# A change to a kernel

A Trainium2 kernel in Tile for eight cores. Each change is traced through the code before it is run; then its result is given, and at the end why.

## The inputs

From the reference program:

~~~python
kernel_name = 'mk_hybrid_d1_jaxref_r8_09f96b'
~~~

The reference program's inputs, by name, type and shape, before any split over the cores:

~~~text
L0_attn_a_x: bfloat16 [4, 256, 256]
L0_attn_a_w_dq: bfloat16 [192, 256]
L0_attn_a_w_uq: bfloat16 [256, 192]
L0_attn_a_w_dkv: bfloat16 [64, 256]
L0_attn_a_w_uk: bfloat16 [256, 64]
L0_attn_a_w_uv: bfloat16 [256, 64]
L0_attn_a_w_qr: bfloat16 [1024, 192]
L0_attn_a_w_kr: bfloat16 [1024, 256]
L0_attn_a_w_out: bfloat16 [256, 256]
L0_attn_b_Wq: bfloat16 [256, 256]
L0_attn_b_Wk: bfloat16 [256, 64]
L0_attn_b_Wv: bfloat16 [256, 64]
L0_attn_b_Wo: bfloat16 [256, 256]
L0_ffn_router_w: bfloat16 [8, 256]
L0_ffn_Wg: bfloat16 [8, 688, 256]
L0_ffn_Wu: bfloat16 [8, 688, 256]
L0_ffn_Wd: bfloat16 [8, 256, 688]
~~~

## The kernel

This version passes the check below. Parts that the changes do not touch are left out, as marked.

~~~python
import ml_dtypes
import numpy as np
import concourse.bass as bass
import concourse.tile as tile
from concourse import mybir
BF = mybir.dt.bfloat16
F32 = mybir.dt.float32
ACTF = mybir.ActivationFunctionType
ALU = mybir.AluOpType
AX = mybir.AxisListType
NEG = -1.0e30
P = 128
CAP = 64
def input_shard_spec():
    return {"L0_attn_a_x": (("core_a", "core_b"), None, None)}
def _tables():
    k = np.arange(P)
    tri = (k[None, :] >= k[:, None]).astype(np.float64)
    ident = np.eye(P)
    rot = np.zeros((P, P))
    for h in range(2):
        for d in range(32):
            rot[h * 64 + d + 32, h * 64 + d] = -1.0
            rot[h * 64 + d, h * 64 + d + 32] = 1.0
    inv = 1.0 / 10000.0 ** (np.arange(0, 64, 2) / 64.0)
    fr = np.arange(256)[:, None] * inv[None, :]
    cos = np.concatenate([np.cos(fr)] * 4, axis=1).T
    sin = np.concatenate([np.sin(fr)] * 4, axis=1).T
    iota = np.tile(np.arange(1, CAP + 1.0)[None, :], (P, 1))
    const = np.concatenate([ident, rot, tri, cos, sin, iota], axis=1)
    madd = np.concatenate([np.zeros((P, P)), np.where(tri.T > 0, 0.0, NEG), np.full((P, P), NEG)], axis=1)
    invb = 1.0 / 10000.0 ** (np.arange(4) / 4.0)
    fb = np.arange(256)[:, None] * invb[None, :]
    cb = np.repeat(np.cos(fb), 2, axis=1)
    sb = np.repeat(np.sin(fb), 2, axis=1)
    sb[:, 0::2] *= -1.0
    hv = np.repeat(np.arange(2.0), P)[:, None]
    rb = np.concatenate([cb, sb, hv], axis=1).reshape(2, P, 17).transpose(1, 0, 2).reshape(P, 34)
    return const, madd, rb
def kernel(tc: tile.TileContext, ins: dict, outs: list) -> None:
    nc = tc.nc
    bf = ml_dtypes.bfloat16
    E = mybir.EngineType
    const_n, madd_n, rb_n = _tables()
    c_const = nc.inline_tensor(const_n.astype(bf), name="c_const")
    c_madd = nc.inline_tensor(madd_n.astype(bf), name="c_madd")
    c_rb = nc.inline_tensor(rb_n.astype(np.float32), name="c_rb")
    x = ins["L0_attn_a_x"][:, :, :].flatten_outer_dims()
    W = {k.replace("L0_", ""): (v[:, :] if len(v.shape) == 2 else v[:, :, :]) for k, v in ins.items()}
    from contextlib import ExitStack
    with ExitStack() as es:
        cp = es.enter_context(tc.sbuf_pool(name="cp", bufs=1))
        wk = es.enter_context(tc.sbuf_pool(name="wk", bufs=2))
        pu = es.enter_context(tc.psum_pool(name="pu", bufs=3))
        psm = es.enter_context(tc.psum_pool(name="psm", bufs=2))
        def U(name):
            return pu.tile([P, 2, 512], F32, name=name, tag="u")
        def S(shape, name, dt=F32):
            return psm.tile(shape, dt, name=name, tag="s")
        def sb(shape, name, dt=BF):
            return cp.tile(shape, dt, name=name)
        es.enter_context(tc.manual_schedule(engines={E.PE, E.Activation, E.DVE, E.Pool}))
        xt = sb([P, 2, 256], "xt")
        nc.sync.dma_start(out=xt[:], in_=x.rearrange("(b p) c -> p b c", p=128))
        const = sb([P, 896 + CAP], "const")
        nc.scalar.dma_start(out=const[:, 0:128], in_=c_const[:, 0:128])
        ident = const[:, 0:128]
        rotp = const[:, 128:256]
        tri = const[:, 256:384]
        rope = const[:, 384:896].rearrange("p (a t) -> p a t", a=2)
# ... lines 71 to 85 left out
        mhalf = sb([P, 2], "mhalf", F32)
        nc.gpsimd.memset(mhalf[:], -0.5)
        ones = sb([P, 1], "ones")
        nc.gpsimd.memset(ones[:], 1.0)
        cqT = sb([P, 2, 128], "cqT")
        nc.gpsimd.memset(cqT[0:64, 1, :], 0.0)
        ckvT = sb([65, 256], "ckvT")
        nc.gpsimd.memset(ckvT[64:65, :], 1.0)
        wuk_p = sb([65, 2, 2, 4, 16], "wuk_p")
        nc.gpsimd.memset(wuk_p[64:65], 0.0)
        wuv_x = sb([65, 16, 17], "wuv_x")
        nc.gpsimd.memset(wuv_x[:, :, 16:17], 0.0)
        nc.gpsimd.memset(wuv_x[64:65], 0.0)
        nc.gpsimd.memset(wuv_x[64:65, :, 16:17], 1.0)
        qn = sb([P, 2, 4, 4, 32], "qn")
        kn = sb([P, 2, 8, 32], "kn")
        vb = sb([P, 2, 8, 9], "vb")
        junk = sb([P, 2], "junk")
        nc.scalar.activation(junk[:, 0:1], ones[:], ACTF.Exp)
        vpid = nc.vector.partition_id()
        half = nc.vector.snap(vpid % 2)
        peer = nc.vector.snap(
            nc.s_assert_within(
                vpid + 1 - (vpid % 2) * 2,
                0,
                7,
                skip_runtime_bounds_check_because="vpid is 0..7 and its pair differs in bit 0",
            )
        )
        h128 = half * 128
        m128 = 128 - half * 128
        zeros = sb([P, 512], "zeros")
        nc.vector.memset(zeros[:], 0.0)
        wuq_p = sb([P, 2, 8, 2, 64], "wuq_p")
        nc.vector.memset(wuq_p[:], 0.0)
        wd5n = sb([P, 8, 2, 128], "wd5n")
        nc.vector.memset(wd5n[:, :, :, 0:80], 0.0)
# ... lines 123 to 129 left out
        for e0 in (0, 4):
            rs_ = slice(e0 * 688, (e0 + 4) * 688)
            nc.sync.dma_start_transpose(out=wgA[:, :, rs_], in_=Wg2[rs_, :])
            nc.sync.dma_start_transpose(out=wuA[:, :, rs_], in_=Wu2[rs_, :])
            step = 4 if e0 == 0 else 2
            for i in range(0, 4, step):
                rs_ = slice((e0 + i) * 256, (e0 + i + step) * 256)
                nc.sync.dma_start_transpose(out=wdA[:, :, rs_], in_=Wd2[rs_, 0:640])
        wg = [wgA[:, :, e * 688 : (e + 1) * 688] for e in range(8)]
        wu = [wuA[:, :, e * 688 : (e + 1) * 688] for e in range(8)]
        wd = [wdA[:, :, e * 256 : (e + 1) * 256] for e in range(8)]
        wqkv = sb([P, 2, 384], "wqkv")
        wob = sb([P, 2, 256], "wob")
        nc.sync.dma_start(out=wqkv[:, :, 256:320], in_=W["attn_b_Wk"].rearrange("(k p) c -> p k c", p=128))
        nc.sync.dma_start(out=wqkv[:, :, 320:384], in_=W["attn_b_Wv"].rearrange("(k p) c -> p k c", p=128))
        nc.sync.dma_start(out=wqkv[:, :, 0:256], in_=W["attn_b_Wq"].rearrange("(k p) c -> p k c", p=128))
        nc.sync.dma_start(out=wob[:], in_=W["attn_b_Wo"].rearrange("(k p) c -> p k c", p=128))
        madd = sb([P, 384], "madd")
        nc.sync.dma_start(out=madd[:], in_=c_madd[:, :])
        def warm(n, cols=512):
            u = U("warm")
            for _ in range(n):
                nc.tensor.matmul(u[:, 0, 0:cols], zeros[:, 0:128], zeros[:, 0:cols], start=True, stop=True)
        def layernorm(src, dst, n, nm):
            st = wk.tile([P, 2, 6], F32, name="st", tag="st")
            mv = wk.tile([P, 2, 2], F32, name="mv", tag="mv")
            rs = wk.tile([P, 2], F32, name="rs", tag="rs")
            for i in range(n):
                nc.vector.bn_stats(out=st[:, i, :], in_=src[:, i, :])
                nc.vector.bn_aggr(out=mv[:, i, :], in_=st[:, i, :])
            nc.vector.tensor_scalar(rs[:, 0:n], mv[:, 0:n, 1], 1e-5, None, op0=ALU.add)
            nc.gpsimd.tensor_tensor(rs[:, 0:n], rs[:, 0:n], mhalf[:, 0:n], op=ALU.pow)
            for i in range(n):
                nc.vector.tensor_scalar(
                    dst[:, i, :], src[:, i, :], mv[:, i, 0:1], rs[:, i : i + 1], op0=ALU.subtract, op1=ALU.mult
                )
        def softmax_ok(ok, o, nh, hd):
            nc.vector.tensor_scalar(ok, o[:, :, hd], 1e30, None, op0=ALU.is_le)
            nc.vector.scalar_tensor_tensor(ok, o[:, :, hd], 1e-20, ok, op0=ALU.is_ge, op1=ALU.mult)
        def not_all(ok, nh, nm):
            cnt = S([1, nh], "cnt")
            nc.tensor.matmul(cnt[:], ones[:], ok, start=True, stop=True)
            cs = wk.tile([1, 1], F32, name="cs", tag="cs")
            nc.vector.tensor_reduce(out=cs[:], in_=cnt[:], axis=AX.X, op=ALU.add)
            fl = sb([1, 1], "fl" + nm, mybir.dt.int32)
            nc.vector.tensor_scalar(fl[:], cs[:], nh * 128 - 0.5, None, op0=ALU.is_lt)
            return fl
        def load_flag(fl, engines=mybir.ALL_ENGINES):
            return nc.values_load(
                fl[0:1, 0:1],
                engines=engines,
                min_val=0,
                max_val=1,
                skip_runtime_bounds_check_because="a comparison gives 0 or 1",
            )
        def finish_attn(o, nh, hd, wT, xin, xout, ok=None):
            rc = wk.tile([P, nh], F32, name="rc", tag="rc")
            nc.vector.reciprocal(rc[:], o[:, :, hd])
            on = wk.tile([P, 256], BF, name="on", tag="on")
            nc.vector.tensor_tensor(
                on[:].rearrange("p (h d) -> p h d", d=hd),
                o[:, :, 0:hd],
                rc[:].unsqueeze(2).to_broadcast([P, nh, hd]),
                op=ALU.mult,
            )
            oT = wk.tile([P, 2, 128], BF, name="oT", tag="oT")
            if ok is not None:
                warm(2)
            t = U("tp")
            tv = t[:].rearrange("p a b -> p (a b)").bitcast(BF)[:, 0:256].rearrange("p (k t) -> p k t", k=2)
            for k in range(2):
                nc.tensor.transpose(tv[:, k, :], on[:, k * 128 : (k + 1) * 128], ident)
            nc.scalar.copy(oT[:], tv)
            if ok is not None:
                softmax_ok(ok, o, nh, hd)
                warm(1)
            y = U("y")[:, 0, 0:256]
            for k in range(2):
                nc.tensor.matmul(y, oT[:, k, :], wT[:, k, :], start=(k == 0), stop=(k == 1))
            nc.vector.tensor_tensor(xout, y, xin, op=ALU.add)
        def slow_head(s, scale, masks, vals, out):
            sm = wk.tile([P, 256], F32, name="sm", tag="sm")
            for b in range(2):
                bs = slice(b * 128, (b + 1) * 128)
                nc.vector.tensor_tensor(sm[:, bs], s[:, bs], masks[b], op=ALU.add)
            nm = wk.tile([P, 2], F32, name="nm", tag="nm")
            nc.vector.tensor_reduce(out=nm[:, 0:1], in_=sm[:], axis=AX.X, op=ALU.max, negate=True)
            nc.vector.tensor_scalar(nm[:, 1:2], nm[:, 0:1], scale, None, op0=ALU.mult)
            p = wk.tile([P, 2, 128], BF, name="p2", tag="p2")
            nc.scalar.activation(p[:].rearrange("p b t -> p (b t)"), sm[:], ACTF.Exp, bias=nm[:, 1:2], scale=scale)
            t = S([P, 2, 128], "tp2", BF)
            for b in range(2):
                nc.tensor.transpose(t[:, b, :], p[:, b, :], ident)
            pT = wk.tile([P, 2, 128], BF, name="pT2", tag="pT2")
            nc.vector.tensor_copy(pT[:], t[:])
            for b in range(2):
                nc.tensor.matmul(out, pT[:, b, :], vals[b], start=(b == 0), stop=(b == 1))
        wdT = sb([P, 2, 256], "wdT")
        xn = sb([P, 2, 256], "xn")
        xnT = sb([P, 2, 256], "xnT")
        xoT = sb([P, 2, 128], "xoT")
# ... lines 231 to 238 left out
        SC_A = float(1.0 / np.sqrt(80.0))
        pts = []
        def keys_mm(hf):
            u = U("k")
            uv = u[:].rearrange("p b (c t) -> p (b c) t", c=2)
            for i in range(4):
                c = hf * 4 + i
                for k in range(2):
                    nc.tensor.matmul(
                        uv[:, i, :], wkrT[:, k, c * 128 : (c + 1) * 128], xnT[:, k, :], start=(k == 0), stop=(k == 1)
                    )
            return uv
        def keys_out(hf, uv):
            for b in range(2):
                c0 = hf * 4 + b * 2
                nc.scalar.copy(km[:, c0 : c0 + 2, :], uv[:, 2 * b : 2 * b + 2, :])
        def keys_rope(hf):
            for b in range(2):
                c0 = hf * 4 + b * 2
                for a in range(2):
                    nc.vector.tensor_tensor(
                        kk[:, a, c0 : c0 + 2, :],
                        km[:, c0 : c0 + 2, :],
                        rope[:, a, :].unsqueeze(1).to_broadcast([P, 2, 256]),
                        op=ALU.mult,
                    )
        def queries_rope(b):
            for a in range(2):
                nc.vector.tensor_tensor(
                    qt[:, a, 4 * b : 4 * b + 4, :],
                    qm[:, 4 * b : 4 * b + 4, :],
                    rope[:, a, bass.ds(h128, 128)].unsqueeze(1).to_broadcast([P, 4, 128]),
                    op=ALU.mult,
                )
        def queries_turn(b):
            cs = slice(4 * b, 4 * b + 4)
            for a, rm, u, copy in (
                (0, rotp, U("qq")[:, 0, :], nc.vector.tensor_copy),
                (1, rotm[:], S([P, 512], "qq1")[:], nc.scalar.copy),
            ):
                nc.tensor.matmul(u, ident, qt[:, a, cs, :].rearrange("p c t -> p (c t)"), start=True, stop=False)
                nc.tensor.matmul(u, rm, qt[:, 1 - a, cs, :].rearrange("p c t -> p (c t)"), start=False, stop=True)
                copy(qq[:, a, cs, :], u.rearrange("p (c t) -> p c t", c=4))
        def content_queries(b, copy):
            u = U("qc")
            uv = u[:, 0, :].rearrange("p (c t) -> p c t", c=4)
            for i in range(4):
                for k in range(2):
                    nc.tensor.matmul(
                        uv[:, i, :],
                        wuq_p[:, k, 4 * b + i, :, :].rearrange("p g d -> p (g d)"),
                        cqT[:, k, :],
                        start=(k == 0),
                        stop=(k == 1),
                    )
            copy(qc[:, 4 * b : 4 * b + 4, :], uv)
        def mla_parts(c):
            return (
                (kk[:, 0, c, :], qq[:, 0, c, :]),
                (kk[:, 1, c, :], qq[:, 1, c, :]),
                (kc[:, c // 4, :], qc[:, c, :]),
            )
        def mla_mask(j):
            nc.vector.tensor_tensor(
                pts[j][:], pts[j][:], mmul[:, bass.ds(m128, 256)].unsqueeze(1).to_broadcast([P, 4, 256]), op=ALU.mult
            )
        def mla_scores_T(j, mask=True):
            u = U("st")
            for cc in range(2):
                for b in range(2):
                    col = (cc * 2 + b) * 128
                    for pi, (kp, qp) in enumerate(mla_parts(2 * j + cc)):
                        for hh in range(2):
                            rr = slice(64 * hh, 64 * hh + 64)
                            nc.tensor.matmul(
                                u[:, hh, col : col + 128],
                                kp[rr, b * 128 : (b + 1) * 128],
                                qp[rr, :],
                                start=(cc == 0 and b == 0 and pi == 0),
                                stop=(cc == 1 and b == 1 and pi == 2),
                            )
            pt = wk.tile([P, 4, 256], BF, name="pt", tag="pt", bufs=3)
            nc.scalar.activation(
                pt[:].rearrange("p a t -> p (a t)"), u[:].rearrange("p a t -> p (a t)"), ACTF.Exp, scale=SC_A
            )
            pts.append(pt)
            if mask:
                mla_mask(j)
        def mla_pv(j):
            for hh in range(2):
                for cc in range(2):
                    h = 4 * j + 2 * cc + hh
                    for b in range(2):
                        nc.tensor.matmul(
                            o[:, h, :],
                            pts[j][:, hh * 2 + cc, b * 128 : (b + 1) * 128],
                            va[:, b, h, :],
                            start=(b == 0),
                            stop=(b == 1),
                        )
        warm(6)
        t = S([P, 2, 256], "tp", BF)
        for k in range(2):
            for b in range(2):
                nc.tensor.transpose(
                    t[:, k, b * 96 : b * 96 + 96], wdq_n[:, b, k * 128 : (k + 1) * 128], ident[0:96, 0:96]
                )
            nc.tensor.transpose(t[:, k, 192:256], wdkv_n[:, k * 128 : (k + 1) * 128], ident[0:64, 0:64])
        warm(2)
        layernorm(xt, xn, 2, "a")
        wuk_n = sb([P, 2, 64], "wuk_n")
        nc.gpsimd.dma_start(out=wuk_n[:], in_=W["attn_a_w_uk"].rearrange("(b p) c -> p b c", p=128))
        wuv_n = sb([P, 2, 64], "wuv_n")
        nc.gpsimd.dma_start(out=wuv_n[:], in_=W["attn_a_w_uv"].rearrange("(b p) c -> p b c", p=128))
        rw_n = sb([8, 256], "rw_n")
        nc.gpsimd.dma_start(out=rw_n[:], in_=W["ffn_router_w"][:, :])
        rb = sb([P, 2, 17], "rb", F32)
        nc.gpsimd.dma_start(out=rb[:].rearrange("p a t -> p (a t)"), in_=c_rb[:, :])
        nc.gpsimd.dma_start(
            out=wd5n[:, :, :, 80:128], in_=W["ffn_Wd"].rearrange("e (b p) i -> p e b i", p=128)[:, :, :, 640:688]
        )
        nc.gpsimd.memset(qn[:], 0.0)
        nc.gpsimd.memset(kn[:], 0.0)
        nc.scalar.copy(wdT[:], t[:])
        t = S([P, 2, 2, 128], "tp", BF)
        for b in range(2):
            for k in range(2):
                nc.tensor.transpose(t[:, k, b, :], xn[:, b, k * 128 : (k + 1) * 128], ident)
        nc.scalar.copy(xnT[:], t[:].rearrange("p k b t -> p k (b t)"))
        nc.vector.tensor_copy(xoT[:], xnT[:, :, bass.ds(h128, 128)])
        rotm = sb([P, 128], "rotm")
        nc.vector.tensor_scalar(rotm[:], rotp, -1.0, None, op0=ALU.mult)
        mmul = sb([P, 384], "mmul")
        nc.vector.memset(mmul[:, 0:128], 1.0)
        nc.vector.tensor_copy(mmul[:, 128:256], tri)
        nc.vector.memset(mmul[:, 256:384], 0.0)
        warm(2)
        uk0 = keys_mm(0)
        t = S([P, 2, 128], "cq")
        for c in range(2):
            for k in range(2):
                nc.tensor.matmul(
                    t[:, c, :], wdT[:, k, c * 64 : c * 64 + 128], xoT[:, k, :], start=(k == 0), stop=(k == 1)
                )
        nc.vector.tensor_copy(cqT[:, 0, :], t[:, 0, :])
        nc.vector.tensor_copy(cqT[64:128, 1, :], t[64:128, 1, :])
        t = S([64, 256], "ckv")
        for k in range(2):
            nc.tensor.matmul(t[:], wdT[:, k, 192:256], xnT[:, k, :], start=(k == 0), stop=(k == 1))
        nc.vector.tensor_copy(ckvT[0:64, :], t[:])
        keys_out(0, uk0)
# ... lines 390 to 416 left out
        for g in range(2):
            nc.scalar.copy(wuk_p[0:64, :, g, :, :], tv[:, :, :, g, :])
        nc.scalar.copy(wuv_x[0:64, :, 0:16], t[:, 1, :].rearrange("p (h d) -> p h d", d=16))
        uk1 = keys_mm(1)
        keys_out(1, uk1)
        queries_turn(0)
        t = S([P, 2, 256], "kc")
        for s_ in range(2):
            nc.tensor.matmul(
                t[:, s_, :], wuk_p[:, s_, :, :, :].rearrange("p g a d -> p (g a d)"), ckvT[:], start=True, stop=True
            )
        nc.vector.tensor_copy(kc[:], t[:])
        content_queries(0, nc.scalar.copy)
        mla_scores_T(0, False)
        keys_rope(1)
        u = U("va")
        for b in range(2):
            nc.tensor.matmul(
                u[:, b, 0:272],
                ckvT[:, b * 128 : (b + 1) * 128],
                wuv_x[:].rearrange("p h d -> p (h d)"),
                start=True,
                stop=True,
            )
        nc.vector.tensor_copy(va[:].rearrange("p b h d -> p b (h d)"), u[:, :, 0:272])
# ... lines 442 to 446 left out
        mla_scores_T(2)
        mla_pv(0)
        mla_scores_T(3)
        mla_pv(1)
        mla_pv(2)
        mla_pv(3)
        xown = xt[:, bass.ds(half, 1), :].rearrange("p o c -> p (o c)")
        x1 = sb([P, 1, 256], "x1", F32)
        rwT = sb([P, 2, 8], "rwT")
        t = S([P, 2, 8], "tp", BF)
        for k in range(2):
            nc.tensor.transpose(t[:, k, :], rw_n[:, k * 128 : (k + 1) * 128], ident[0:8, 0:8])
        nc.scalar.copy(rwT[:], t[:])
        ok1 = sb([P, 24], "ok1")
        finish_attn(o, 16, 16, woT, xown, x1[:, 0, :], ok1[:, 0:16])
        def slow_mla():
            masks = [madd[:, bass.ds(m128 + b * 128, 128)] for b in range(2)]
            o2 = U("o2")[:, 0, 0:272].rearrange("p (h d) -> p h d", d=17)
            for s_ in range(2):
                with tc.For_i(0, 4, 1) as ci:
                    cd = bass.ds(ci + 4 * s_, 1)
                    qs = wk.tile([P, 3, 128], BF, name="qs", tag="qs")
                    ks = wk.tile([P, 2, 256], BF, name="ks", tag="ks")
                    for a in range(2):
                        nc.vector.tensor_copy(qs[:, a, :], qq[:, a, cd, :].rearrange("p o t -> p (o t)"))
                        nc.vector.tensor_copy(ks[:, a, :], kk[:, a, cd, :].rearrange("p o t -> p (o t)"))
                    nc.vector.tensor_copy(qs[:, 2, :], qc[:, cd, :].rearrange("p o t -> p (o t)"))
                    for hh in range(2):
                        rr = slice(64 * hh, 64 * hh + 64)
                        hd = bass.ds(ci * 2 + (8 * s_ + hh), 1)
                        s = U("s2")[:, 0, 0:256]
                        for a in range(3):
                            kp = ks[rr, a, :] if a < 2 else kc[rr, s_, :]
                            nc.tensor.matmul(s, qs[rr, a, :], kp, start=(a == 0), stop=(a == 2))
                        slow_head(
                            s,
                            SC_A,
                            masks,
                            [va[:, b, hd, :].rearrange("p o d -> p (o d)") for b in range(2)],
                            o2[:, hd, :].rearrange("p o d -> p (o d)"),
                        )
            finish_attn(o2, 16, 16, woT, xown, x1[:, 0, :])
        def center_T(xin, fast=True):
            st = wk.tile([P, 6], F32, name="st1", tag="st1")
            mv = wk.tile([P, 2], F32, name="mv1", tag="mv1")
            rs = wk.tile([P, 1], F32, name="rs1", tag="rs1")
            nc.vector.bn_stats(out=st[:], in_=xin[:, 0, :])
            nc.vector.bn_aggr(out=mv[:], in_=st[:])
            xc = wk.tile([P, 256], BF, name="xc", tag="xc")
            nc.vector.tensor_scalar(xc[:], xin[:, 0, :], mv[:, 0:1], None, op0=ALU.subtract)
            nc.gpsimd.tensor_scalar(rs[:], mv[:, 1:2], 1e-5, None, op0=ALU.add)
            nc.gpsimd.tensor_tensor(rs[:], rs[:], mhalf[:, 0:1], op=ALU.pow)
            xT = wk.tile([P, 2, 128], BF, name="xT", tag="xT")
            t = S([P, 2, 128], "tp", BF)
            for k in range(2):
                nc.tensor.transpose(t[:, k, :], xc[:, k * 128 : (k + 1) * 128], ident)
            if fast:
                warm(1)
            nc.vector.tensor_copy(xT[:], t[:])
            return xc, xT, rs
        def gates(lg, m8, sel, rs, nb, cm):
            nc.vector.tensor_tensor(nb[:], nb[:], rs[:], op=ALU.mult)
            th = wk.tile([P, 8], F32, name="th", tag="th")
            nc.scalar.activation(th[:], lg[:], ACTF.Tanh, bias=nb[:, 0:1], scale=rs[:, 0:1])
            nc.vector.tensor_scalar(th[:], th[:], 1.0, 0.5, op0=ALU.add, op1=ALU.mult)
            nc.vector.tensor_tensor(cm[:], th[:], sel[:], op=ALU.mult)
        def slow_moe(xin, acc):
# ... lines 514 to 517 left out
            xn1 = wk.tile([P, 256], BF, name="xn1", tag="xn1")
            nc.vector.tensor_scalar(xn1[:], xc[:], rs[:, 0:1], None, op0=ALU.mult)
            m8 = wk.tile([P, 8], F32, name="m8", tag="m8")
            nc.vector.max(m8[:], lg[:])
            sel = wk.tile([P, 8], BF, name="sel", tag="sel")
            nc.vector.tensor_scalar(sel[:], lg[:], m8[:, 1:2], None, op0=ALU.is_ge)
            nb = wk.tile([P, 1], F32, name="nb", tag="nb")
            nc.vector.tensor_scalar(nb[:], m8[:, 0:1], m8[:, 1:2], -0.5, op0=ALU.add, op1=ALU.mult)
            cm = wk.tile([P, 8], F32, name="cms", tag="cms")
            gates(lg, m8, sel, rs, nb, cm)
            xnT1 = wk.tile([P, 2, 128], BF, name="xnT1", tag="oT")
# ... lines 529 to 532 left out
            accf = wk.tile([P, 256], F32, name="accf", tag="sm")
            nc.vector.tensor_copy(accf[:], xin[:, 0, :])
            with tc.For_i(0, 8, 1) as ei:
                hd = []
                for hf in range(2):
# ... lines 538 to 550 left out
                    sg = wk.tile([P, 384], BF, name="sg", tag="sg")
                    nc.scalar.activation(sg[:], u[:, 0, 0:384], ACTF.Silu)
                    h = wk.tile([P, 6, CAP], BF, name="h", tag="h", bufs=7)
# ... lines 554 to 566 left out
                ysc = wk.tile([P, 256], F32, name="ysc", tag="ysc")
# ... lines 568 to 570 left out
        def moe(xin, acc, nm, ok, nh, slow_attention):
# ... lines 572 to 590 left out
            xn1 = wk.tile([P, 256], BF, name="xn1", tag="xn1")
            nc.vector.tensor_scalar(xn1[:], xc[:], rs[:, 0:1], None, op0=ALU.mult)
            m8 = wk.tile([P, 8], F32, name="m8", tag="m8")
            nc.vector.max(m8[:], lg[:])
            sel = wk.tile([P, 8], BF, name="sel", tag="sel")
# ... lines 596 to 599 left out
            nb = wk.tile([P, 1], F32, name="nb", tag="nb")
            nc.vector.tensor_scalar(nb[:], m8[:, 0:1], m8[:, 1:2], -0.5, op0=ALU.add, op1=ALU.mult)
            posm = wk.tile([P, 8], BF, name="posm", tag="posm")
            nc.vector.tensor_tensor(posm[:], pos[:], sel[:], op=ALU.mult)
            G = wk.tile([P, 8, CAP], BF, name="G", tag="G")
            xg = wk.tile([P, 8, 2, CAP], BF, name="xg", tag="xg")
            groups = ((0, 2), (2, 3), (5, 3))
            def one_hot(e0, n):
                nc.vector.tensor_tensor(
                    G[:, e0 : e0 + n, :],
                    iota.unsqueeze(1).to_broadcast([P, n, CAP]),
                    posm[:, e0 : e0 + n].unsqueeze(2).to_broadcast([P, n, CAP]),
                    op=ALU.is_equal,
                )
            def gather(e0, n):
                u = S([P, 2, n, CAP], "xg")
                for k in range(2):
                    nc.tensor.matmul(
                        u[:, k, :, :].rearrange("p e s -> p (e s)"),
                        xn1[:, k * 128 : (k + 1) * 128],
                        G[:, e0 : e0 + n, :].rearrange("p e s -> p (e s)"),
                        start=True,
                        stop=True,
                    )
                nc.scalar.copy(xg[:, e0 : e0 + n, :, :].rearrange("p e k s -> p k e s"), u[:])
            hs = {}
            ys = {}
            def gate_up(e, c_lo, c_hi, uu):
# ... lines 628 to 639 left out
                sg = wk.tile([P, n * CAP], BF, name="sg", tag="sg")
                nc.scalar.activation(sg[:], uu[:, 0, 0 : n * CAP], ACTF.Silu)
                h = wk.tile([P, n, CAP], BF, name="h", tag="h", bufs=7)
# ... lines 643 to 647 left out
            def down(p2, y):
                for c in range(6):
                    for i in range(2):
                        e = 2 * p2 + i
                        rhs = wd[e][:, c, :] if c < 5 else wd5[:, e, :]
                        nc.tensor.matmul(y[64 * i : 64 * i + 64, :], hs[e, c], rhs, start=(c == 0), stop=(c == 5))
                yb = wk.tile([P, 256], BF, name="yb", tag="yb")
                nc.scalar.copy(yb[:], y)
                ys[p2] = yb
            def combine(p2):
                nc.tensor.matmul(out, CT[:, p2, :], ys[p2][:], start=(p2 == 0), stop=(p2 == 3))
# ... lines 659 to 663 left out
            cm = wk.tile([P, 8], F32, name="cm", tag="cm")
            gates(lg, m8, sel, rs, nb, cm)
            nc.vector.tensor_scalar(ok[:, nh : nh + 8], posm[:], CAP + 0.5, None, op0=ALU.is_le)
            GC = wk.tile([P, 8, CAP], BF, name="GC", tag="GC")
# ... lines 668 to 675 left out
            CT = wk.tile([P, 4, 128], BF, name="CT", tag="CT")
# ... lines 677 to 700 left out
        moe(x1, x2, "m1", ok1, 16, slow_mla)
        nc.scalar.activation(junk[:, 1:2], x2[:, 0, 0:1], ACTF.Exp)
        kvo = sb([P, 136], "kvo")
        vo = kvo[:, 64:136].rearrange("p (h d) -> p h d", d=9)
        nc.vector.memset(vo[:, :, 8:9], 1.0)
        kva = sb([P, 8, 136], "kva")
        KT = sb([P, 2, 2, 128], "KT")
        qT = sb([P, 2, 4, 128], "qT")
        SC_B = float(1.0 / np.sqrt(8.0))
        rbh = rb[:, bass.ds(half, 1), :].rearrange("p o t -> p (o t)")
        halfcol = rbh[:, 16:17]
        def rope_b(src, n, nm):
            t1 = wk.tile([P, n, 8], F32, name="t1" + nm, tag="t1" + nm)
            tt = wk.tile([P, n, 4, 2], F32, name="tt" + nm, tag="tt" + nm)
            nc.vector.tensor_tensor(
                t1[:],
                src.rearrange("p (h d) -> p h d", d=8),
                ropeb[:, 0:8].unsqueeze(1).to_broadcast([P, n, 8]),
                op=ALU.mult,
            )
            qv4 = src.rearrange("p (h d two) -> p h d two", d=4, two=2)
            sv = ropeb[:, 8:16].rearrange("p (d two) -> p d two", two=2)
            for par in range(2):
                nc.vector.tensor_tensor(
                    tt[:, :, :, par],
                    qv4[:, :, :, 1 - par],
                    sv[:, :, par].unsqueeze(1).to_broadcast([P, n, 4]),
                    op=ALU.mult,
                )
            return t1[:], tt[:].rearrange("p h d two -> p h (d two)")
        def keys_T(b, copy):
            t = S([P, 2, 128], "tp", BF)
            for hf in range(2):
                nc.tensor.transpose(
                    t[:, hf, :], kn[:, b, hf * 4 : hf * 4 + 4, :].rearrange("p a b -> p (a b)"), ident
                )
            copy(KT[:, :, b, :], t[:])
        def queries_T(hf, copy):
            t1, tt = rope_b(q[:, hf * 128 : hf * 128 + 128], 16, "q")
            nc.vector.tensor_tensor(
                qn[:, hf, :, :, 0:8].rearrange("p j r d -> p r j d"),
                t1.rearrange("p (r j) d -> p r j d", j=4),
                tt.rearrange("p (r j) d -> p r j d", j=4),
                op=ALU.add,
            )
            t = S([P, 4, 128], "tp", BF)
            for j in range(4):
                nc.tensor.transpose(t[:, j, :], qn[:, hf, j, :, :].rearrange("p a b -> p (a b)"), ident)
            copy(qT[:, hf, :, :], t[:])
        units = [(b, hf, p2) for b in range(2) for hf in range(2) for p2 in range(2)]
        pts = {}
        def scores_T(n):
            b, hf, p2 = units[n]
            u = U("st")
            for i in range(2):
                r = 2 * p2 + i
                rr = slice(32 * r, 32 * r + 32)
                nc.tensor.matmul(
                    u[:, i, :],
                    KT[rr, hf, b, :],
                    qT[rr, hf, :, :].rearrange("p j t -> p (j t)"),
                    start=True,
                    stop=True,
                )
            pt = wk.tile([P, 8, 128], BF, name="pt", tag="pt", bufs=3)
            nc.scalar.activation(
                pt[:].rearrange("p a t -> p (a t)"), u[:].rearrange("p a t -> p (a t)"), ACTF.Exp, scale=SC_B
            )
            pts[n] = pt
        def mask_T(n):
            nc.vector.tensor_tensor(pts[n][:], pts[n][:], tri.unsqueeze(1).to_broadcast([P, 8, 128]), op=ALU.mult)
        def weigh(n):
            b, hf, p2 = units[n]
            for i in range(2):
                g = hf * 4 + 2 * p2 + i
                for j in range(4):
                    nc.tensor.matmul(
                        ob[:, g * 4 + j, :],
                        pts[n][:, i * 4 + j, :],
                        vb[:, b, g, :],
                        start=(n == 0 and i == 0 and j == 0),
                        stop=(n == 7 and i == 1 and j == 3),
                    )
        _, xT, rs = center_T(x2)
        kp = S([P, 64], "kp")
        for k in range(2):
            nc.tensor.matmul(kp[:], xT[:, k, :], wqkv[:, k, 256:320], start=(k == 0), stop=(k == 1))
        vp = S([P, 64], "vp")
        for k in range(2):
# ... lines 790 to 793 left out
        ropeb = wk.tile([P, 16], F32, name="ropeb", tag="ropeb")
        nc.vector.tensor_scalar(ropeb[:], rbh[:, 0:16], rs[:, 0:1], None, op0=ALU.mult)
        nc.scalar.mul(vo[:, :, 0:8], vp[:].rearrange("p (h d) -> p h d", d=8), rs[:, 0:1])
        t1, tt = rope_b(kp[:], 8, "k")
        nc.vector.tensor_tensor(kvo[:, 0:64].rearrange("p (h d) -> p h d", d=8), t1, tt, op=ALU.add)
        with tc.collective(replica_groups=[list(range(8))], shared_outs=[kva[:]], sems=1) as cc:
            (recv,) = cc.sems
            inc = cc.remote_dma_broadcast_einops(kva[:], kvo[:], remote_sem=recv, repeat="R p f -> S p R f")
            cc.wait_inc(recv, inc, acquire=[kva[:]])
        nc.vector.tensor_tensor(kn[:, 0, :, 0:8], t1, tt, op=ALU.add)
        keys_T(0, nc.scalar.copy)
        queries_T(0, nc.scalar.copy)
        ob = S([P, 32, 9], "ob")
        scores_T(0)
        scores_T(1)
        queries_T(1, nc.vector.tensor_copy)
        nc.vector.tensor_copy(vb[:, 0, :, :], vo)
        scores_T(2)
        scores_T(3)
        mask_T(0)
        weigh(0)
        kvp = kva[:, bass.ds(peer, 1), :].rearrange("p o f -> p (o f)")
        nc.vector.tensor_copy(kn[:, 1, :, 0:8], kvp[:, 0:64].rearrange("p (h d) -> p h d", d=8))
        keys_T(1, nc.vector.tensor_copy)
        nc.vector.tensor_tensor(
            vb[:, 1, :, :],
            kvp[:, 64:136].rearrange("p (h d) -> p h d", d=9),
            halfcol.unsqueeze(1).to_broadcast([P, 8, 9]),
            op=ALU.mult,
        )
        mask_T(1)
        scores_T(4)
        weigh(1)
        mask_T(2)
        scores_T(5)
        weigh(2)
# ... lines 830 to 835 left out
        weigh(6)
        weigh(7)
        x3 = sb([P, 1, 256], "x3", F32)
        ok2 = sb([P, 40], "ok2")
        finish_attn(ob, 32, 8, wob, x2[:, 0, :], x3[:, 0, :], ok2[:, 0:32])
        def slow_gqa():
            masks = [madd[:, 128:256], madd[:, bass.ds(256 - half * 256, 128)]]
            o2 = U("o2")[:, 0, 0:288].rearrange("p (h d) -> p h d", d=9)
            with tc.For_i(0, 4, 1) as j:
                qs = wk.tile([P, 2, 128], BF, name="qs2", tag="qs2")
                for hf in range(2):
                    nc.vector.tensor_copy(qs[:, hf, :], qT[:, hf, bass.ds(j, 1), :].rearrange("p o t -> p (o t)"))
                for g in range(8):
                    rr = slice(32 * (g % 4), 32 * (g % 4) + 32)
                    s = U("s2")[:, 0, 0:256]
                    nc.tensor.matmul(
                        s,
                        qs[rr, g // 4, :],
                        KT[rr, g // 4, :, :].rearrange("p b t -> p (b t)"),
                        start=True,
                        stop=True,
                    )
                    slow_head(
                        s,
                        SC_B,
                        masks,
                        [vb[:, b, g, :] for b in range(2)],
                        o2[:, bass.ds(j + 4 * g, 1), :].rearrange("p o d -> p (o d)"),
                    )
            finish_attn(o2, 32, 8, wob, x2[:, 0, :], x3[:, 0, :])
        yo = sb([P, 1, 256], "yo")
        moe(x3, yo, "m2", ok2, 32, slow_gqa)
        ya = [sb([64, 8, 256], f"ya{i}") for i in range(2)]
        ov = outs[0][:, :, :].flatten_outer_dims().rearrange("(r p) f -> p r f", p=128)
        with tc.collective(replica_groups=[list(range(8))], shared_outs=[ya[0][:], ya[1][:]], sems=2) as cc:
            for i in range(2):
                inc = cc.remote_dma_broadcast_einops(
                    ya[i][:], yo[64 * i : 64 * i + 64, 0, :], remote_sem=cc.sems[i], repeat="R p f -> S p R f"
                )
            for i in range(2):
                cc.wait_inc(cc.sems[i], inc, acquire=[ya[i][:]])
        for i in range(2):
            nc.sync.dma_start(out=ov[64 * i : 64 * i + 64, :, :], in_=ya[i][:])
~~~

## The check

Each version is built for the chip and then run in the instruction-level simulator with its race detector on. The run must end, and the outputs must be finite and agree with the reference within bounds. A version can fail by a data race, a semaphore race, a deadlock, NaN or inf, wrong values, a read of memory that it has not written, or a refusal by the build. The simulator fills memory that was never written with NaN and refuses most reads of bytes that still belong to an earlier tile. Tile gives a tile its slot at its first write; tiles of one tag take their slots in the order in which the code first writes them, while other ready work may be reordered; a deadlock over slots is found when the kernel is built.

## Change 1, to the kernel above

~~~diff
--- before.py
+++ after.py
@@ -28,22 +28,25 @@
     sin = np.concatenate([np.sin(fr)] * 4, axis=1).T
     iota = np.tile(np.arange(1, CAP + 1.0)[None, :], (P, 1))
     const = np.concatenate([ident, rot, tri, cos, sin, iota], axis=1)
-    madd = np.concatenate([np.zeros((P, P)), np.where(tri.T > 0, 0.0, NEG), np.full((P, P), NEG)], axis=1)
     invb = 1.0 / 10000.0 ** (np.arange(4) / 4.0)
-    fb = np.arange(256)[:, None] * invb[None, :]
-    cb = np.repeat(np.cos(fb), 2, axis=1)
-    sb = np.repeat(np.sin(fb), 2, axis=1)
-    sb[:, 0::2] *= -1.0
-    hv = np.repeat(np.arange(2.0), P)[:, None]
-    rb = np.concatenate([cb, sb, hv], axis=1).reshape(2, P, 17).transpose(1, 0, 2).reshape(P, 34)
-    return const, madd, rb
+    rb = np.zeros((P, 2, 20))
+    for half in range(2):
+        top = k < 64
+        fb = (k + 128 * (top == bool(half)))[:, None] * invb[None, :]
+        rb[:, half, 0:8] = np.repeat(np.cos(fb), 2, axis=1)
+        rb[:, half, 8:16] = np.repeat(np.sin(fb), 2, axis=1)
+        rb[:, half, 8:16:2] *= -1.0
+        rb[:, half, 16] = top * half
+        rb[:, half, 17] = 1 - top * half
+        rb[:, half, 18] = NEG * top * (1 - half)
+        rb[:, half, 19] = NEG if half else NEG * top
+    return const, rb.reshape(P, 40)
 def kernel(tc: tile.TileContext, ins: dict, outs: list) -> None:
     nc = tc.nc
     bf = ml_dtypes.bfloat16
     E = mybir.EngineType
-    const_n, madd_n, rb_n = _tables()
+    const_n, rb_n = _tables()
     c_const = nc.inline_tensor(const_n.astype(bf), name="c_const")
-    c_madd = nc.inline_tensor(madd_n.astype(bf), name="c_madd")
     c_rb = nc.inline_tensor(rb_n.astype(np.float32), name="c_rb")
     x = ins["L0_attn_a_x"][:, :, :].flatten_outer_dims()
     W = {k.replace("L0_", ""): (v[:, :] if len(v.shape) == 2 else v[:, :, :]) for k, v in ins.items()}
@@ -99,7 +102,7 @@
         nc.gpsimd.memset(wuv_x[64:65, :, 16:17], 1.0)
         qn = sb([P, 2, 4, 4, 32], "qn")
         kn = sb([P, 2, 8, 32], "kn")
-        vb = sb([P, 2, 8, 9], "vb")
+        vb = sb([P, 3, 8, 9], "vb")
         junk = sb([P, 2], "junk")
         nc.scalar.activation(junk[:, 0:1], ones[:], ACTF.Exp)
         vpid = nc.vector.partition_id()
@@ -112,8 +115,8 @@
                 skip_runtime_bounds_check_because="vpid is 0..7 and its pair differs in bit 0",
             )
         )
-        h128 = half * 128
-        m128 = 128 - half * 128
+        qa = bass.ds(half * 128, 64)
+        qb = bass.ds(192 - half * 128, 64)
         zeros = sb([P, 512], "zeros")
         nc.vector.memset(zeros[:], 0.0)
         wuq_p = sb([P, 2, 8, 2, 64], "wuq_p")
@@ -144,8 +147,6 @@
         nc.sync.dma_start(out=wqkv[:, :, 320:384], in_=W["attn_b_Wv"].rearrange("(k p) c -> p k c", p=128))
         nc.sync.dma_start(out=wqkv[:, :, 0:256], in_=W["attn_b_Wq"].rearrange("(k p) c -> p k c", p=128))
         nc.sync.dma_start(out=wob[:], in_=W["attn_b_Wo"].rearrange("(k p) c -> p k c", p=128))
-        madd = sb([P, 384], "madd")
-        nc.sync.dma_start(out=madd[:], in_=c_madd[:, :])
         def warm(n, cols=512):
             u = U("warm")
             for _ in range(n):
@@ -207,6 +208,15 @@
             for k in range(2):
                 nc.tensor.matmul(y, oT[:, k, :], wT[:, k, :], start=(k == 0), stop=(k == 1))
             nc.vector.tensor_tensor(xout, y, xin, op=ALU.add)
+        def additive(m, n):
+            ms = wk.tile([P, n, 128], BF, name="ms", tag="ms")
+            nc.vector.tensor_copy(ms[:].rearrange("p b t -> p (b t)"), m)
+            t = S([P, n, 128], "tp2", BF)
+            for b in range(n):
+                nc.tensor.transpose(t[:, b, :], ms[:, b, :], ident)
+            ma = wk.tile([P, 2, 128], F32, name="ma", tag="ma")
+            nc.vector.tensor_scalar(ma[:, 0:n, :], t[:], -1.0, -NEG, op0=ALU.add, op1=ALU.mult)
+            return [ma[:, b, :] for b in range(2)]
         def slow_head(s, scale, masks, vals, out):
             sm = wk.tile([P, 256], F32, name="sm", tag="sm")
             for b in range(2):
@@ -267,7 +277,7 @@
                 nc.vector.tensor_tensor(
                     qt[:, a, 4 * b : 4 * b + 4, :],
                     qm[:, 4 * b : 4 * b + 4, :],
-                    rope[:, a, bass.ds(h128, 128)].unsqueeze(1).to_broadcast([P, 4, 128]),
+                    ropeq[:, a, :].unsqueeze(1).to_broadcast([P, 4, 128]),
                     op=ALU.mult,
                 )
         def queries_turn(b):
@@ -300,7 +310,7 @@
             )
         def mla_mask(j):
             nc.vector.tensor_tensor(
-                pts[j][:], pts[j][:], mmul[:, bass.ds(m128, 256)].unsqueeze(1).to_broadcast([P, 4, 256]), op=ALU.mult
+                pts[j][:], pts[j][:], zmask[:, bass.ds(half * 256, 256)].unsqueeze(1).to_broadcast([P, 4, 256]), op=ALU.mult
             )
         def mla_scores_T(j, mask=True):
             u = U("st")
@@ -352,7 +362,7 @@
         nc.gpsimd.dma_start(out=wuv_n[:], in_=W["attn_a_w_uv"].rearrange("(b p) c -> p b c", p=128))
         rw_n = sb([8, 256], "rw_n")
         nc.gpsimd.dma_start(out=rw_n[:], in_=W["ffn_router_w"][:, :])
-        rb = sb([P, 2, 17], "rb", F32)
+        rb = sb([P, 2, 20], "rb", F32)
         nc.gpsimd.dma_start(out=rb[:].rearrange("p a t -> p (a t)"), in_=c_rb[:, :])
         nc.gpsimd.dma_start(
             out=wd5n[:, :, :, 80:128], in_=W["ffn_Wd"].rearrange("e (b p) i -> p e b i", p=128)[:, :, :, 640:688]
@@ -365,13 +375,13 @@
             for k in range(2):
                 nc.tensor.transpose(t[:, k, b, :], xn[:, b, k * 128 : (k + 1) * 128], ident)
         nc.scalar.copy(xnT[:], t[:].rearrange("p k b t -> p k (b t)"))
-        nc.vector.tensor_copy(xoT[:], xnT[:, :, bass.ds(h128, 128)])
+        nc.vector.tensor_copy(xoT[:, :, 0:64], xnT[:, :, qa])
+        nc.vector.tensor_copy(xoT[:, :, 64:128], xnT[:, :, qb])
+        ropeq = sb([P, 2, 128], "ropeq")
+        nc.vector.tensor_copy(ropeq[:, :, 0:64], rope[:, :, qa])
+        nc.vector.tensor_copy(ropeq[:, :, 64:128], rope[:, :, qb])
         rotm = sb([P, 128], "rotm")
         nc.vector.tensor_scalar(rotm[:], rotp, -1.0, None, op0=ALU.mult)
-        mmul = sb([P, 384], "mmul")
-        nc.vector.memset(mmul[:, 0:128], 1.0)
-        nc.vector.tensor_copy(mmul[:, 128:256], tri)
-        nc.vector.memset(mmul[:, 256:384], 0.0)
         warm(2)
         uk0 = keys_mm(0)
         t = S([P, 2, 128], "cq")
@@ -428,6 +438,20 @@
         nc.vector.tensor_copy(kc[:], t[:])
         content_queries(0, nc.scalar.copy)
         mla_scores_T(0, False)
+        tri0, tri1 = tri[:, 0:64], tri[:, 64:128]
+        zmask = sb([P, 512], "zmask")
+        for c, v in enumerate((tri0, 1.0, 0.0, tri1, 1.0, tri1, tri0, 0.0)):
+            cs = slice(c * 64, c * 64 + 64)
+            if isinstance(v, float):
+                nc.gpsimd.memset(zmask[:, cs], v)
+            else:
+                nc.gpsimd.tensor_copy(zmask[:, cs], v)
+        ymask = sb([P, 256], "ymask")
+        nc.gpsimd.tensor_copy(ymask[:, 0:128], tri)
+        nc.gpsimd.tensor_copy(ymask[0:64, 128:192], tri[0:64, 0:64])
+        nc.gpsimd.memset(ymask[64:128, 128:192], 1.0)
+        nc.gpsimd.memset(ymask[0:64, 192:256], 0.0)
+        nc.gpsimd.tensor_copy(ymask[64:128, 192:256], tri[64:128, 64:128])
         keys_rope(1)
         u = U("va")
         for b in range(2):
@@ -450,7 +474,13 @@
         mla_pv(1)
         mla_pv(2)
         mla_pv(3)
-        xown = xt[:, bass.ds(half, 1), :].rearrange("p o c -> p (o c)")
+        psel = sb([P, P], "psel")
+        nc.vector.tensor_copy(psel[:, 0:64], ident[:, 0:64])
+        nc.vector.tensor_copy(psel[:, 64:128], ident[:, bass.ds(64 - half * 64, 64)])
+        xot = sb([P, 256], "xot")
+        nc.vector.tensor_copy(xot[0:64], xt[0:64, bass.ds(half, 1), :].rearrange("p o c -> p (o c)"))
+        nc.vector.tensor_copy(xot[64:128], xt[64:128, bass.ds(1 - half, 1), :].rearrange("p o c -> p (o c)"))
+        xown = xot[:]
         x1 = sb([P, 1, 256], "x1", F32)
         rwT = sb([P, 2, 8], "rwT")
         t = S([P, 2, 8], "tp", BF)
@@ -460,7 +490,7 @@
         ok1 = sb([P, 24], "ok1")
         finish_attn(o, 16, 16, woT, xown, x1[:, 0, :], ok1[:, 0:16])
         def slow_mla():
-            masks = [madd[:, bass.ds(m128 + b * 128, 128)] for b in range(2)]
+            masks = additive(zmask[:, bass.ds(half * 256, 256)], 2)
             o2 = U("o2")[:, 0, 0:272].rearrange("p (h d) -> p h d", d=17)
             for s_ in range(2):
                 with tc.For_i(0, 4, 1) as ci:
@@ -708,7 +738,8 @@
         qT = sb([P, 2, 4, 128], "qT")
         SC_B = float(1.0 / np.sqrt(8.0))
         rbh = rb[:, bass.ds(half, 1), :].rearrange("p o t -> p (o t)")
-        halfcol = rbh[:, 16:17]
+        qTu = sb([P, 2, 4, 64], "qTu")
+        vpn = sb([P, 72], "vpn")
         def rope_b(src, n, nm):
             t1 = wk.tile([P, n, 8], F32, name="t1" + nm, tag="t1" + nm)
             tt = wk.tile([P, n, 4, 2], F32, name="tt" + nm, tag="tt" + nm)
@@ -728,11 +759,15 @@
                     op=ALU.mult,
                 )
             return t1[:], tt[:].rearrange("p h d two -> p h (d two)")
-        def keys_T(b, copy):
-            t = S([P, 2, 128], "tp", BF)
+        def keys_T(b, sel, copy):
+            t = S([P, 2, 128], "tk")
             for hf in range(2):
-                nc.tensor.transpose(
-                    t[:, hf, :], kn[:, b, hf * 4 : hf * 4 + 4, :].rearrange("p a b -> p (a b)"), ident
+                nc.tensor.matmul(
+                    t[:, hf, :],
+                    kn[:, b, hf * 4 : hf * 4 + 4, :].rearrange("p a b -> p (a b)"),
+                    sel,
+                    start=True,
+                    stop=True,
                 )
             copy(KT[:, :, b, :], t[:])
         def queries_T(hf, copy):
@@ -755,32 +790,56 @@
             for i in range(2):
                 r = 2 * p2 + i
                 rr = slice(32 * r, 32 * r + 32)
+                if b == 0:
+                    nc.tensor.matmul(
+                        u[:, i, :],
+                        KT[rr, hf, 0, :],
+                        qT[rr, hf, :, :].rearrange("p j t -> p (j t)"),
+                        start=True,
+                        stop=True,
+                    )
+                    continue
+                cs = slice(i * 256, i * 256 + 256)
                 nc.tensor.matmul(
-                    u[:, i, :],
-                    KT[rr, hf, b, :],
-                    qT[rr, hf, :, :].rearrange("p j t -> p (j t)"),
+                    u[0:64, 0, cs],
+                    KT[rr, hf, 1, 0:64],
+                    qTu[rr, hf, :, :].rearrange("p j t -> p (j t)"),
                     start=True,
                     stop=True,
                 )
-            pt = wk.tile([P, 8, 128], BF, name="pt", tag="pt", bufs=3)
+                nc.tensor.matmul(u[64:128, 0, cs], KT[rr, hf, 1, 64:128], qT[rr, hf, :, 64:128], start=True, stop=True)
+            w = 128 if b == 0 else 64
+            pt = wk.tile([P, 8, w], BF, name=f"pt{b}", tag=f"pt{b}", bufs=3)
             nc.scalar.activation(
-                pt[:].rearrange("p a t -> p (a t)"), u[:].rearrange("p a t -> p (a t)"), ACTF.Exp, scale=SC_B
+                pt[:].rearrange("p a t -> p (a t)"),
+                u[:].rearrange("p a t -> p (a t)")[:, 0 : 8 * w],
+                ACTF.Exp,
+                scale=SC_B,
             )
             pts[n] = pt
         def mask_T(n):
-            nc.vector.tensor_tensor(pts[n][:], pts[n][:], tri.unsqueeze(1).to_broadcast([P, 8, 128]), op=ALU.mult)
+            nc.vector.tensor_tensor(
+                pts[n][:], pts[n][:], ymask[:, bass.ds(half * 128, 128)].unsqueeze(1).to_broadcast([P, 8, 128]), op=ALU.mult
+            )
         def weigh(n):
             b, hf, p2 = units[n]
             for i in range(2):
                 g = hf * 4 + 2 * p2 + i
                 for j in range(4):
-                    nc.tensor.matmul(
-                        ob[:, g * 4 + j, :],
-                        pts[n][:, i * 4 + j, :],
-                        vb[:, b, g, :],
-                        start=(n == 0 and i == 0 and j == 0),
-                        stop=(n == 7 and i == 1 and j == 3),
-                    )
+                    lhsT = pts[n][:, i * 4 + j, :]
+                    if b == 0:
+                        nc.tensor.matmul(
+                            ob[:, g * 4 + j, :], lhsT, vb[:, 0, g, :], start=(n == 0 and i == 0 and j == 0), stop=False
+                        )
+                    else:
+                        for c in range(2):
+                            nc.tensor.matmul(
+                                ob[64 * c : 64 * c + 64, g * 4 + j, :],
+                                lhsT,
+                                vb[:, 1 + c, g, :],
+                                start=False,
+                                stop=(n == 7 and i == 1 and j == 3),
+                            )
         _, xT, rs = center_T(x2)
         kp = S([P, 64], "kp")
         for k in range(2):
@@ -801,7 +860,7 @@
             inc = cc.remote_dma_broadcast_einops(kva[:], kvo[:], remote_sem=recv, repeat="R p f -> S p R f")
             cc.wait_inc(recv, inc, acquire=[kva[:]])
         nc.vector.tensor_tensor(kn[:, 0, :, 0:8], t1, tt, op=ALU.add)
-        keys_T(0, nc.scalar.copy)
+        keys_T(0, ident, nc.scalar.copy)
         queries_T(0, nc.scalar.copy)
         ob = S([P, 32, 9], "ob")
         scores_T(0)
@@ -814,13 +873,16 @@
         weigh(0)
         kvp = kva[:, bass.ds(peer, 1), :].rearrange("p o f -> p (o f)")
         nc.vector.tensor_copy(kn[:, 1, :, 0:8], kvp[:, 0:64].rearrange("p (h d) -> p h d", d=8))
-        keys_T(1, nc.vector.tensor_copy)
-        nc.vector.tensor_tensor(
-            vb[:, 1, :, :],
-            kvp[:, 64:136].rearrange("p (h d) -> p h d", d=9),
-            halfcol.unsqueeze(1).to_broadcast([P, 8, 9]),
-            op=ALU.mult,
-        )
+        keys_T(1, psel[:], nc.vector.tensor_copy)
+        for hf in range(2):
+            nc.vector.tensor_copy(qTu[:, hf, :, :], qT[:, hf, :, bass.ds(64 - half * 64, 64)])
+        nc.vector.tensor_copy(vpn[:], kvp[:, 64:136])
+        vx = S([P, 72], "vx")
+        nc.tensor.matmul(vx[:], psel[:], vpn[:], start=True, stop=True)
+        for c in range(2):
+            nc.vector.tensor_scalar(
+                vb[:, 1 + c, :, :].rearrange("p h d -> p (h d)"), vx[:], rbh[:, 16 + c : 17 + c], None, op0=ALU.mult
+            )
         mask_T(1)
         scores_T(4)
         weigh(1)
@@ -839,7 +901,13 @@
         ok2 = sb([P, 40], "ok2")
         finish_attn(ob, 32, 8, wob, x2[:, 0, :], x3[:, 0, :], ok2[:, 0:32])
         def slow_gqa():
-            masks = [madd[:, 128:256], madd[:, bass.ds(256 - half * 256, 128)]]
+            masks = additive(ymask[:, bass.ds(half * 128, 128)], 1)
+            for b in range(2):
+                nc.vector.tensor_copy(
+                    masks[1][:, b * 64 : b * 64 + 64], rbh[:, 18 + b : 19 + b].to_broadcast([P, 64])
+                )
+            vx = wk.tile([P, 8, 9], BF, name="vxs", tag="vxs")
+            nc.vector.tensor_tensor(vx[:], vb[:, 1, :, :], vb[:, 2, :, :], op=ALU.add)
             o2 = U("o2")[:, 0, 0:288].rearrange("p (h d) -> p h d", d=9)
             with tc.For_i(0, 4, 1) as j:
                 qs = wk.tile([P, 2, 128], BF, name="qs2", tag="qs2")
@@ -859,7 +927,7 @@
                         s,
                         SC_B,
                         masks,
-                        [vb[:, b, g, :] for b in range(2)],
+                        [vb[:, 0, g, :], vx[:, g, :]],
                         o2[:, bass.ds(j + 4 * g, 1), :].rearrange("p o d -> p (o d)"),
                     )
             finish_attn(o2, 32, 8, wob, x2[:, 0, :], x3[:, 0, :])
@@ -874,5 +942,8 @@
                 )
             for i in range(2):
                 cc.wait_inc(cc.sems[i], inc, acquire=[ya[i][:]])
-        for i in range(2):
-            nc.sync.dma_start(out=ov[64 * i : 64 * i + 64, :, :], in_=ya[i][:])
+        nc.sync.dma_start(out=ov[0:64, :, :], in_=ya[0][:])
+        ow = ov.rearrange("p (b h) f -> p b h f", h=2)
+        yw = ya[1][:].rearrange("p (b h) f -> p b h f", h=2)
+        for h in range(2):
+            nc.sync.dma_start(out=ow[64:128, :, h, :], in_=yw[:, :, 1 - h, :])
~~~

### Trace

1. The hunks, in order.
   - `_tables`: `madd` is dropped and `rb` becomes [P,40], two halves of 20 columns.
   - `vb` grows to [P,3,8,9]. `h128`/`m128` become the slices `qa`/`qb`. The `madd` tile and its DMA go.
   - `additive` is new: tags `ms`, `ma`, and an `S` tile of tag `s`.
   - `queries_rope` reads `ropeq`; `mla_mask` reads `zmask`. `xoT` and `ropeq` are each filled by two copies, and `mmul` goes.
   - `zmask` [P,512] and `ymask` [P,256] are written by GpSimd.
   - `psel` and `xot` are new; `xown` is `xot[:]`. `slow_mla` takes its masks from `additive`.
   - `qTu` and `vpn` are new. `keys_T` becomes a matmul with `sel` into an F32 `S` tile.
   - `scores_T` for b=1: four 64-partition matmuls into `u[..., 0, cs]`; tags `pt0`, `pt1`.
   - `mask_T` reads `ymask`. `weigh` for b=1 writes 64-partition halves of `ob`.
   - `vx`, `vb[:, 1 + c]`, the `slow_gqa` masks, and three output DMAs.

2. Token assignment. `qa` starts at `half*128`, `qb` at `192 - half*128`. Half 0 owns tokens 0–63 and 192–255; half 1 owns 128–191 and 64–127. In `_tables`, `k + 128 * (top == bool(half))` gives 0–63 and 192–255 for half 0, and 128–191 and 64–127 for half 1. `xot` takes block `half` on the top rows and `1-half` on the bottom rows, which agrees. RoPE positions and residual rows match.

3. Is `zmask` right? Its eight 64-column chunks are tri0, 1, 0, tri1, then 1, tri1, tri0, 0.
   - Half 0, keys 0–127: queries 0–63 get tri0, queries 192–255 get 1. Keys 128–255: 0, then tri1.
   - Half 1, keys 0–127: queries 128–191 get 1, queries 64–127 get tri1. Keys 128–255: tri0, then 0.
   
   All 512 columns are written, before the first printed masked call, `mla_scores_T(2)`. The unmasked j=0 tile must be masked in left-out lines 442 to 446, which also follow the writes. These are SBUF-only GpSimd operations, so no PSUM rule is touched. Closed.

4. Is `ymask` fully written? Columns 0:128 hold tri. Columns 128:192 hold tri on top and 1 below; 192:256 hold 0 on top and tri below. For half 1, own keys are 128–191 then 64–127: queries 128–191 see tri and 1, queries 64–127 see 0 and tri. Correct.

5. Peer keys. `psel` is identity for half 0; for half 1, columns 64:128 repeat `ident[:, 0:64]`.
   - Half 0 receives 128–191 on top and 64–127 below. `qTu` is `qT` columns 64:128, so both key halves meet queries 192–255. `vb` plane 1 is multiplied by column 16, which is 0, and plane 2 by column 17, which is 1. Queries 0–63 get nothing from the peer, as they should.
   - Half 1 has keys 0–63 in both halves. The top half meets queries 128–191 through `qTu`, the bottom half meets queries 64–127. Plane 1 keeps top rows and feeds output rows 0:64; plane 2 keeps bottom rows and feeds 64:128.
   
   The values are right. `psel`, `vpn` and `qTu` are all written before their reads.

6. Does `weigh` keep its accumulation? The first matmul (n=0, i=0, j=0) writes 128 partitions with `start=True` and so clears the bank's bits in all four quadrants. Every later one has `start=False`, including the 64-row ones. These use all 128 contraction rows and differ only in column tile, with disjoint partitions. By the Trainium skill's PSUM page, different column tiles may write one bank together. Closed.

7. Slots of tag `s` (two): `ob` holds one during attention B. The first `tk` and the query transposes come before its first write, in `weigh(0)`; the second `tk` and `vx` take the other in turn, each released by reads that precede the next tile's write. `tk` is 1 KiB and `vx` 288 bytes, both within a bank. No cycle appears. The new `pt0`/`pt1` add 9 KiB per partition; the total cannot be formed from the printed lines.

8. `scores_T`, b=1. Previously the two iterations wrote `u[:, i, :]`. `U` is [P,2,512] F32, 4 KiB, so index i selected a bank of its own. Now both write index 0, with `cs` 0:256 for i=0 and 256:512 for i=1. For n=4 (b=1, hf=0, p2=0) the PE stream is:
   - i=0: `rr` 0:32, output partitions 0:64, columns 0:256;
   - i=0: `rr` 0:32, output partitions 64:128, columns 0:256;
   - i=1: `rr` 32:64, output partitions 0:64, columns 256:512;
   - i=1: `rr` 32:64, output partitions 64:128, columns 256:512.
   
   Bytes are disjoint, 512 fp32 exactly fill the bank, and the activation reads `[:, 0 : 8 * w]` with w=64, which is 512 written columns. A second `start=True` clears only bits, and nothing accumulates later. Data would be right if the writes never overlapped in time.

9. Can they overlap? The row tile follows the operands' start partition: 0 for i=0 and 32 for i=1. The Trainium skill's TensorE page says matmuls on distinct row groups run concurrently, starting about 4 ns apart, while 256 columns take over 100 ns even warm. So the first and third matmuls stream at once into one bank and quadrants 0 and 1; the second and fourth do so in quadrants 2 and 3.

10. Does something serialize them? All four are on PE with no data dependence, and the columns are disjoint. Tile's bank tracking orders two different engines; two TensorE instructions get queue order only, and that is not enough across row tiles. The Trainium skill's PSUM page says different row tiles may not write one bank at once, that software must order them, and that two such writes into one bank × quadrant raise the collision error. No line adds a wait.

11. Is the layout elsewhere the same? `mla_scores_T` uses `rr` 64*hh with `u[:, hh, ...]`, a bank for each row tile. The b=0 branch keeps `u[:, i, :]`. `slow_gqa` allocates a fresh `s` for each g. Only the b=1 branch puts two row tiles in one bank, and it does so for each of n=4..7, p2=1 using rows 64 and 96.

12. Remaining places. `additive` turns 1/0 into 0/NEG after the transpose. Columns 18 and 19 mask the peer keys consistently with step 5, and `vx` sums planes that never overlap in a row. Outputs: `ow[64:128, :, h, :]` takes core `1-h` of each pair, so tokens 192–255 land in block 1 and 64–127 in block 0. The three-dimensional moving operand `qT[rr, hf, :, 64:128]` has 4×64 = 256 elements against 256 output columns. Correct.

13. Weighing. Token arithmetic, masks, accumulation and outputs hold. The fault is step 8's: two row tiles writing one PSUM bank and quadrant with no order but the queue, met at `scores_T(4)` on every core. It is a bank conflict and would be reported ahead of any value error. The remaining doubt is whether the simulator's detector models concurrency between row tiles. The forecast is a PSUM bank conflict.

Verdict before the run: it fails with a data race (chance of passing: 23 in 100).

### Result

The version failed with a data race.

~~~text
concourse.bass_interp.WorkerRaceCondition: Worker process crashed during simulation: 1 (exit code 1), 2 (exit code 1), 3 (exit code 1), 4 (exit code 1), 5 (exit code 1), 6 (exit code 1), 7 (exit code 1), 8 (exit code 1)
Worker 1 raised bass_rust.PsumBankConflict: PSUM bank conflict (core 0): PE WRITE(st_1323) and the earlier PE WRITE(st_1323) both use PSUM bank 4, partitions 0-31, and nothing orders them: the earlier instruction is PE instruction #1100 and engine PE is only synchronized with PE instructions through #1096. PSUM collision: two Tensor Engine matmuls from different row tiles (stationary operands at SBUF partitions 0 and 32, tiling mode 32x64) write the same PSUM bank quadrant (partitions 0-63 and 0-63) without ordering. The PE array runs different row tiles of one tiling mode concurrently; on trn [cut]
Prior Instruction I-1324 :  PE Matmult wait:S[Activation_88]>=66 out=[dt.float32@st_1323_set:[[1024, 64], [1, 256]]] in=[dt.bfloat16@qTu_1209_set:[[512, 32], [1, 256]], dt.bfloat16@KT_1207_set+128:[[512, 32], [1, 64]]] start_tensor_calc=True stop_tensor_calc=True tile_size=(32, 64) tile_position=(0, 0) ldweights=False  layer=timed_kernel
Current Instruction I-1326 :  PE Matmult out=[dt.float32@st_1323_set+256:[[1024, 64], [1, 256]]] in=[dt.bfloat16@qTu_1209_set+16384:[[512, 32], [1, 256]], dt.bfloat16@KT_1207_set+16512:[[512, 32], [1, 64]]] start_tensor_calc=True stop_tensor_calc=True tile_size=(32, 64) tile_position=(32, 0) ldweights=False  layer=timed_kernel
Prior Instruction Traceback:
File "kernel.py", line 887, in kernel
scores_T(4)
File "kernel.py", line 803, in scores_T
nc.tensor.matmul(
~~~

## Trying a fix

Steps 8 to 10 found this: I-1324 and I-1326 are the `i=0` and `i=1` matmuls of `scores_T(4)`, row tiles 0 and 32, unordered in bank 4 of `st_1323`. The repair gives each `i` its own bank and makes the activation gather both.

~~~diff
--- before.py
+++ after.py
@@ -800,7 +800,6 @@
                     )
                     continue
-                cs = slice(i * 256, i * 256 + 256)
                 nc.tensor.matmul(
-                    u[0:64, 0, cs],
+                    u[0:64, i, 0:256],
                     KT[rr, hf, 1, 0:64],
                     qTu[rr, hf, :, :].rearrange("p j t -> p (j t)"),
@@ -808,10 +807,10 @@
                     stop=True,
                 )
-                nc.tensor.matmul(u[64:128, 0, cs], KT[rr, hf, 1, 64:128], qT[rr, hf, :, 64:128], start=True, stop=True)
+                nc.tensor.matmul(u[64:128, i, 0:256], KT[rr, hf, 1, 64:128], qT[rr, hf, :, 64:128], start=True, stop=True)
             w = 128 if b == 0 else 64
             pt = wk.tile([P, 8, w], BF, name=f"pt{b}", tag=f"pt{b}", bufs=3)
             nc.scalar.activation(
-                pt[:].rearrange("p a t -> p (a t)"),
-                u[:].rearrange("p a t -> p (a t)")[:, 0 : 8 * w],
+                pt[:].rearrange("p (i a) t -> p i (a t)", i=2),
+                u[:, :, 0 : 4 * w],
                 ACTF.Exp,
                 scale=SC_B,
~~~

Each row tile now has its own bank, and the two matmuls left in a bank share a row tile and write disjoint partitions. The activation reads 2×512 columns for b=0 and 2×256 for b=1, all written, in the order that `weigh` indexes. `U` already holds two banks, so no space is added. The remaining risk is a fault behind the stop, in the split `weigh` or the output order; steps 6 and 12 hold, so passing is likely. Chance of passing: 88 in 100.

The patched version passed the check.

The run confirms the patch: the check ends with no conflict and right values, and the split `weigh` and the output order that the forecast doubted passed with it; the patched version was not run on a chip. It cures the fault by placement and adds no wait. It gives up only the packing of a b=1 unit into one bank; the token split and the 64-column scores stay. The printed code shows no other place to mend.

## Why change 1 failed

The deciding rule stands on the Trainium skill's PSUM page and in the message: different row tiles may not write one bank quadrant at once, and software must order them. Before the change, `u[:, i, :]` protected these lines: index `i` steps 512 F32, 2 KiB, so each row tile had a bank of its own. On a chip the collision is real: the page measured error 1004 at four or more fp32 columns per matmul, and here there are 256.

The trace in hindsight. The forecast of the trace was right, by the real cause. Steps 8 to 10 decided it, and they hold.

Step 3 rested on left-out lines for the j=0 mask. The result settles step 13's doubt: the detector models row-tile concurrency. The patched version keeps the token split, masks and `weigh`, and its outputs agreed with the reference.

To carry over: when a change packs matmuls of one tiling mode whose operands start at different 32-row partitions into one PSUM tile, check that each row tile writes its own bank, or that a wait or an explicit drain orders their writes to one bank quadrant, since disjoint columns and queue order do not separate them.
